# A change to a kernel

A Trainium2 kernel in raw Bass. Each change is traced through the code before it is run; then its result is given, and at the end why.

## The reference

~~~python
import numpy as np
import jax
import jax.numpy as jnp
def _softmax(x, axis=-1):
    return jax.nn.softmax(x, axis=axis)
def _gelu(x):
    return jax.nn.gelu(x, approximate=True)
def _silu(x):
    return jax.nn.silu(x)
def _sigmoid(x):
    return jax.nn.sigmoid(x)
def _layernorm(x, axis=-1, eps=1e-05):
    m = jnp.mean(x, axis=axis, keepdims=True)
    v = jnp.var(x, axis=axis, keepdims=True)
    return (x - m) / jnp.sqrt(v + eps)
def _scatter_add(tgt, idx, src, axis=0):
    return tgt.at[idx].add(src)
def _segment_sum(src, seg, n):
    return jax.ops.segment_sum(src, seg, n)
kernel_name = 'mk_prb_d1_jaxref_r8_5eaeaf'
def setup_inputs(seed: int=0):
    np.random.seed(seed)
    _w = jnp.asarray
    def _L0_attn_setup():
        import jax, jax.numpy as jnp
        import numpy as np
        B, L, D_MODEL = (2, 128, 256)
        D_INNER, D_STATE, D_CONV, DT_RANK = (512, 16, 4, 128)
        def _scan_op(c1, c2):
            a1, b1 = c1
            a2, b2 = c2
            return (a1 * a2, a2 * b1 + b2)
        key = jax.random.key(seed)
        ks = jax.random.split(key, 12)
        s_in = 1.0 / np.sqrt(D_MODEL)
        s_xp = 1.0 / np.sqrt(D_INNER)
        hidden_states = jax.random.normal(ks[0], (B, L, D_MODEL), dtype=jnp.float32)
        in_proj_w = jax.random.uniform(ks[1], (2 * D_INNER, D_MODEL), minval=-s_in, maxval=s_in)
        conv_w = jax.random.uniform(ks[2], (D_INNER, D_CONV), minval=-0.5, maxval=0.5)
        conv_b = jax.random.uniform(ks[3], (D_INNER,), minval=-0.5, maxval=0.5)
        x_proj_w = jax.random.uniform(ks[4], (DT_RANK + 2 * D_STATE, D_INNER), minval=-s_xp, maxval=s_xp)
        dt_std = DT_RANK ** (-0.5)
        dt_proj_w = jax.random.uniform(ks[5], (D_INNER, DT_RANK), minval=-dt_std, maxval=dt_std)
        dt = jnp.exp(jax.random.uniform(ks[6], (D_INNER,)) * (np.log(0.1) - np.log(0.001)) + np.log(0.001))
        dt = jnp.clip(dt, 0.0001)
        dt_proj_b = dt + jnp.log(-jnp.expm1(-dt))
        A_log = jnp.log(jnp.tile(jnp.arange(1, D_STATE + 1, dtype=jnp.float32), (D_INNER, 1)))
        D = jnp.ones((D_INNER,), dtype=jnp.float32)
        out_proj_w = jax.random.uniform(ks[7], (D_MODEL, D_INNER), minval=-s_xp, maxval=s_xp)
        return {'hidden_states': hidden_states, 'in_proj_w': in_proj_w, 'conv_w': conv_w, 'conv_b': conv_b, 'x_proj_w': x_proj_w, 'dt_proj_w': dt_proj_w, 'dt_proj_b': dt_proj_b, 'A_log': A_log, 'D': D, 'out_proj_w': out_proj_w}
    _L0_attn_in = _L0_attn_setup()
    def _L0_ffn_setup():
        import jax, jax.numpy as jnp
        import numpy as np
        NUM_EXPERTS = 64
        TOP_K = 8
        HIDDEN = 256
        INTER = 128
        key = jax.random.key(seed)
        k1, k2, k3, k4 = jax.random.split(key, 4)
        scale = 1.0 / np.sqrt(HIDDEN)
        hidden_states = jax.random.normal(k1, (4, 256, HIDDEN), dtype=jnp.float32)
        gate_w = jax.random.normal(k2, (NUM_EXPERTS, HIDDEN), dtype=jnp.float32) * scale
        w13 = jax.random.normal(k3, (NUM_EXPERTS, 2 * INTER, HIDDEN), dtype=jnp.float32) * scale
        w2 = jax.random.normal(k4, (NUM_EXPERTS, HIDDEN, INTER), dtype=jnp.float32) * (1.0 / np.sqrt(INTER))
        return {'hidden_states': hidden_states, 'gate_w': gate_w, 'w13': w13, 'w2': w2}
    _L0_ffn_in = _L0_ffn_setup()
    _d = {'L0_attn_hidden_states': _L0_attn_in['hidden_states'], 'L0_attn_in_proj_w': _L0_attn_in['in_proj_w'], 'L0_attn_conv_w': _L0_attn_in['conv_w'], 'L0_attn_conv_b': _L0_attn_in['conv_b'], 'L0_attn_x_proj_w': _L0_attn_in['x_proj_w'], 'L0_attn_dt_proj_w': _L0_attn_in['dt_proj_w'], 'L0_attn_dt_proj_b': _L0_attn_in['dt_proj_b'], 'L0_attn_A_log': _L0_attn_in['A_log'], 'L0_attn_D': _L0_attn_in['D'], 'L0_attn_out_proj_w': _L0_attn_in['out_proj_w'], 'L0_ffn_gate_w': _L0_ffn_in['gate_w'], 'L0_ffn_w13': _L0_ffn_in['w13'], 'L0_ffn_w2': _L0_ffn_in['w2']}
    _x0 = _d['L0_attn_hidden_states']
    _d['L0_attn_hidden_states'] = jax.random.normal(jax.random.fold_in(jax.random.key(seed), 1), (2, 512, 256), dtype=_x0.dtype)
    del _x0
    return _d
def reference(L0_attn_hidden_states, L0_attn_in_proj_w, L0_attn_conv_w, L0_attn_conv_b, L0_attn_x_proj_w, L0_attn_dt_proj_w, L0_attn_dt_proj_b, L0_attn_A_log, L0_attn_D, L0_attn_out_proj_w, L0_ffn_gate_w, L0_ffn_w13, L0_ffn_w2):
    def _L0_attn_ref(hidden_states, in_proj_w, conv_w, conv_b, x_proj_w, dt_proj_w, dt_proj_b, A_log, D, out_proj_w):
        import jax, jax.numpy as jnp
        import numpy as np
        B, L, D_MODEL = (2, 128, 256)
        D_INNER, D_STATE, D_CONV, DT_RANK = (512, 16, 4, 128)
        def _scan_op(c1, c2):
            a1, b1 = c1
            a2, b2 = c2
            return (a1 * a2, a2 * b1 + b2)
        d_inner = conv_w.shape[0]
        d_conv = conv_w.shape[1]
        d_state = A_log.shape[1]
        dt_rank = dt_proj_w.shape[1]
        xz = jnp.einsum('bld,ed->ble', hidden_states, in_proj_w)
        x, z = jnp.split(xz, 2, axis=-1)
        x_t = x.transpose(0, 2, 1)
        kern = conv_w[:, None, :]
        x_c = jax.lax.conv_general_dilated(x_t, kern, window_strides=(1,), padding=[(d_conv - 1, 0)], feature_group_count=d_inner)
        x = (x_c + conv_b[None, :, None]).transpose(0, 2, 1)
        x = jax.nn.silu(x)
        x_dbl = jnp.einsum('bld,ed->ble', x, x_proj_w)
        dt = x_dbl[..., :dt_rank]
        Bm = x_dbl[..., dt_rank:dt_rank + d_state]
        Cm = x_dbl[..., dt_rank + d_state:]
        dt = jnp.einsum('blr,dr->bld', dt, dt_proj_w) + dt_proj_b
        dt = jax.nn.softplus(dt + dt_proj_b)
        A = -jnp.exp(A_log)
        deltaA = jnp.exp(dt[..., None] * A)
        deltaB_u = dt[..., None] * Bm[:, :, None, :] * x[..., None]
        _, states = jax.lax.associative_scan(_scan_op, (deltaA, deltaB_u), axis=1)
        y = jnp.sum(states * Cm[:, :, None, :], axis=-1) + x * D
        y = y * z
        return jnp.einsum('bld,ed->ble', y, out_proj_w)
    def _L0_ffn_ref(hidden_states, gate_w, w13, w2):
        import jax, jax.numpy as jnp
        import numpy as np
        NUM_EXPERTS = 64
        TOP_K = 8
        HIDDEN = 256
        INTER = 128
        orig_shape = hidden_states.shape
        x = hidden_states.reshape(-1, HIDDEN)
        logits = jnp.einsum('th,eh->te', x, gate_w)
        probs = jax.nn.softmax(logits, axis=-1)
        topk_w, topk_idx = jax.lax.top_k(probs, TOP_K)
        combine = (jax.nn.one_hot(topk_idx, NUM_EXPERTS, dtype=x.dtype) * topk_w[..., None]).sum(axis=1)
        def step(acc, inp):
            w13_e, w2_e, c = inp
            g = x @ w13_e[:INTER].T
            u = x @ w13_e[INTER:].T
            h = jax.nn.silu(g) * u
            o = h @ w2_e.T
            return (acc + c[:, None] * o, None)
        out0 = jnp.zeros_like(x)
        out, _ = jax.lax.scan(step, out0, (w13, w2, combine.T))
        return out.reshape(orig_shape)
    x = L0_attn_hidden_states
    xn = _layernorm(x, axis=-1)
    x = x + _L0_attn_ref(xn, L0_attn_in_proj_w, L0_attn_conv_w, L0_attn_conv_b, L0_attn_x_proj_w, L0_attn_dt_proj_w, L0_attn_dt_proj_b, L0_attn_A_log, L0_attn_D, L0_attn_out_proj_w) + _L0_ffn_ref(xn, L0_ffn_gate_w, L0_ffn_w13, L0_ffn_w2)
    return x
_drawn_inputs = setup_inputs
def setup_inputs(seed=0):
    import zlib
    import numpy as np
    out = dict(_drawn_inputs(seed))
    spreads = {'L0_attn_D': (1.0, 0.6)}
    factors = {'L0_attn_x_proj_w': 8.0,
     'L0_attn_dt_proj_w': 8.0,
     'L0_attn_dt_proj_b': 8.0,
     'L0_attn_A_log': 8.0}
    for name, (base, spread) in spreads.items():
        noise = np.random.default_rng([zlib.crc32(name.encode()), seed]).standard_normal(out[name].shape)
        drawn = base * np.exp(spread * noise) if base else spread * noise
        out[name] = jnp.asarray(drawn.astype(out[name].dtype))
    for name, factor in factors.items():
        out[name] = (out[name] * factor).astype(out[name].dtype)
    return out
~~~

## The kernel

This version passes the check below. Parts that the changes do not touch are left out, as marked.

~~~python
from contextlib import ExitStack
import concourse.bass as bass
from concourse import mybir
F32 = mybir.dt.float32
BF16 = mybir.dt.bfloat16
I32 = mybir.dt.int32
U32 = mybir.dt.uint32
ALU = mybir.AluOpType
ACT = mybir.ActivationFunctionType
AX = mybir.AxisListType
P = 128
B, L, DM = 2, 512, 256
DI, NS, DC, R = 512, 16, 4, 128
E, K, INTER = 64, 8, 128
T = B * L
NT = T // P
KD = DM // P
DT = DI // P
G = B * DT
UNITS = G * NS
TILES = T * K // P + E
WGU = KD * 2 * INTER
WCOL = WGU + DM
PAIRS = TILES // 2
LAG = 4
EPS = 1e-5
C = 2
CW, CB, DTB, DSKIP, ALOG, NPAR = 0, DC, DC + 1, DC + 2, DC + 3, DC + 3 + NS
assert UNITS == P and TILES == 128 and NT == G and L == 512 and DM == 2 * P and 2 * INTER == DM
def program(nc, x, w_in, par, w_x, w_dt, w_out, w_gate, w_moe, out, bc_dram, slot_x, slot_y):
    with ExitStack() as ctx:
        def sb(name, shape, dt=F32):
            return ctx.enter_context(nc.sbuf_tensor(name, shape, dt))
        def sem(name):
            return ctx.enter_context(nc.semaphore(name))
# ... lines 36 to 49 left out
        wx = sb("wx", [P, DT, R + 3 * 2 * NS])
        parts = sb("parts", [3 * 2 * NS, L], BF16)
        pick = sb("pick", [3 * 2 * NS, 2 * NS], BF16)
        wdt = sb("wdt", [P, DI])
        wout = sb("wout", [P, DT, DM])
        wgate = sb("wgate", [P, KD, E])
        ident = sb("ident", [P, P])
# ... lines 57 to 90 left out
        PS = [ctx.enter_context(nc.psum_tensor(f"bank{i}", [P, 512], F32)) for i in range(8)]
        xT = xw[:, 0].rearrange("p (k t) -> p k t", k=KD)
        win = xw[:, 1].rearrange("p (k e) -> p k e", k=KD)
        zeros = bc[:, 0:2].rearrange("p a b l -> p (a b l)")
# ... lines 95 to 106 left out
        hps = [hp[:], mask[:].rearrange("p t e -> p (t e)")]
# ... lines 108 to 111 left out
        hc_first = whole + [wdt[:], xg[:, 0].rearrange("p j d -> p (j d)"), xg[:, 1].rearrange("p j d -> p (j d)"),
                            wx[:].rearrange("p t n -> p (t n)")[:, 0:L]] + [
            f[:].rearrange("p t e -> p (t e)") for f in (mask, prob, key)] + [hp[:], hc[:, 0], hc[:, 1]]
# ... lines 115 to 119 left out
                dt_sb[:, 0:DT].rearrange("p g l -> p (g l)").rearrange("p (k d) -> p k d", k=K),
                dtu[:, 0:DT].rearrange("p g l -> p (g l)").rearrange("p (k d) -> p k d", k=K)]
        room = xw[:].rearrange("p a b -> p (a b)")
        w_buf = [room[:, i * WCOL:(i + 1) * WCOL] for i in range(4)] + [wring[:, i] for i in range(4)]
        x_buf = [xg[:].rearrange("p a j d -> p (a j) d"), room[:, 4 * WCOL:4 * WCOL + 4 * DM].rearrange("p (j d) -> p j d", j=4)]
        Y_ACC, ROW, H, XT, GU, YT = PS[0], [PS[1], PS[2]], PS[3], PS[4], [PS[5], PS[6]], PS[7]
        def dA_light(n):
            return ROW[n % 2][:] if n % NS else dA[:, 0]
        OUT = [PS[i][:, 0:DM] for i in (4, 5, 6, 7, 1, 2, 4, 5)]
        ld_x, ld_x1, ld_gate, ld_in, ld_par, ld_wx, ld_wdt, ld_wout = map(
            sem, "ld_x ld_x1 ld_gate ld_in ld_par ld_wx ld_wdt ld_wout".split())
        consts, zset = sem("consts"), sem("zset")
        zeroed = sem("zeroed")
        ln, sd_ready = sem("ln"), sem("sd_ready")
        xt_ps, xt_ready = sem("xt_ps"), sem("xt_ready")
        pe_r, rt, ac_r = sem("pe_r"), sem("rt"), sem("ac_r")
        paired, ids = sem("paired"), sem("ids")
        in_ps, in_ready, in_tap = sem("in_ps"), sem("in_ready"), sem("in_tap")
        conv = [sem(f"conv{d}") for d in range(DT)]
        u_ready = sem("u_ready")
        bc_ps, bc_row, bc_st = map(sem, "bc_ps bc_row bc_st".split())
        bc_ld = [sem(f"bc_ld{q}") for q in range(NS // 4)]
        split, picked = sem("split"), sem("picked")
        row_ps = [sem("row_ps0"), sem("row_ps1")]
        row_ok = [sem("row_ok0"), sem("row_ok1")]
        dr_ps, dr_ready = sem("dr_ps"), sem("dr_ready")
        dt_ps, dt_abs, dt_max = sem("dt_ps"), sem("dt_abs"), sem("dt_max")
        sp_x, sp_s, sp_c, sp_ln, sp_v, a_exp, small = map(sem, "sp_x sp_s sp_c sp_ln sp_v a_exp small".split())
        scat, ld_res = sem("scat"), sem("ld_res")
        dA_ok, dbu_ok, dbv_ok, scan_ok, hc_ok, hp_ok, acc_ok, y_out, yz_ok = map(
            sem, "dA_ok dbu_ok dbv_ok scan_ok hc_ok hp_ok acc_ok y_out yz_ok".split())
        xg_ld = [sem(f"xg_ld{i}") for i in range(2)]
        w_ld = [sem(f"w_ld{i}") for i in range(8)]
        y_st = [sem("y_st0"), sem("y_st1")]
        t_ok, xc_ok, gu_ok, th_ok, gt_ok, hh_ok, ye_ok, yc_ok = map(
            sem, "t_ok xc_ok gu_ok th_ok gt_ok hh_ok ye_ok yc_ok".split())
        tick = sem("tick")
        g_ld = [sem(f"g_ld{i}") for i in range(4)]
        z_ps, z_ok, c8_eq, c8_pr, c8_ok = map(sem, "z_ps z_ok c8_eq c8_pr c8_ok".split())
        dg_ok, cb_ok, cb_out, o_ps, fin, o_st = map(sem, "dg_ok cb_ok cb_out o_ps fin o_st".split())
        x_t = x.rearrange("(t p) d -> p t d", p=P)
        out_t = out.rearrange("(t p) d -> p t d", p=P)
        slot_x_t = slot_x.rearrange("(i p j) d -> i p j d", j=4, p=P)
        slot_y_t = slot_y.rearrange("(i p a j) d -> i a p j d", a=2, j=2, p=P)
        bc_v = bc_dram.rearrange("(c n) l -> c n l", c=2)
        CONSTS = 6
        RT_SUB, RT_PROB, RT_MAX, RT_REP, RT_MASK = 2, 5, 5 + NT, 5 + 2 * NT, 6 + 2 * NT
        RT_CUM0, RT_CUM, RT_NT, RT_BASE, RT_UPTO, RT_POS, RT_CMP, RT_KEY = range(RT_MASK + 1, RT_MASK + 9)
        RT_K8 = RT_KEY + NT
        RT_SLOT, RT_SLOT1, RT_TILE = RT_K8 + 1, RT_K8 + 2, RT_K8 + 3
        SP_STEPS = 3
        G1, GH, G2, G3 = 1, DT - 1, G - 2, G - 1
        QG = NS // 2
        RING, PART = 8, 4
        LIGHT = 3 * QG // 2
        V_HEAVY, V_LAST = (GH - G1) * LIGHT, (GH - G1) * LIGHT + 2 * QG
        assert V_LAST + (G2 - GH - 1) * LIGHT == PAIRS
        ZERO_DMAS = 16
        Z_BANK = [PS[i] for i in (0, 1, 2, 3, 1, 2, 4, 5)]
        PROJ = {9: (4, 0), 11: (4, 1), 13: (5, 0), 15: (5, 1), 17: (6, 0), 19: (6, 1), 21: (7, 0), 23: (7, 1),
                25: (6, 2), 27: (7, 2), 29: (4, 2), 30: (5, 2)}
        block = ctx.enter_context(nc.Block())
        def at(t, i):
            return t[:, bass.ds(i, 1)].rearrange("p a l -> p (a l)")
        @block.sync
        def _(sp):
            sp.dma_start(x_sb[:, 0:NT // 2], x_t[:, 0:NT // 2]).then_inc(ld_x, 16)
            sp.dma_start(x_sb[:, NT // 2:NT], x_t[:, NT // 2:NT]).then_inc(ld_x1, 16)
            sp.dma_start(wgate[:], w_gate.rearrange("(k p) e -> p k e", p=P)).then_inc(ld_gate, 16)
            sp.dma_start(win, w_in.rearrange("(k p) e -> p k e", p=P)).then_inc(ld_in, 16)
            sp.dma_start(pars[:], par.rearrange("(t p) n -> p t n", p=P)).then_inc(ld_par, 16)
            sp.wait_ge(zset, 1)
            n = TILES * P // ZERO_DMAS
            for i in range(ZERO_DMAS):
                sp.dma_start(slot_x[i * n:(i + 1) * n].rearrange("(p r) d -> p (r d)", p=P), zeros).then_inc(zeroed, 16)
                if i == 0:
                    sp.dma_start(wx[:], w_x.rearrange("(t p) n -> p t n", p=P)).then_inc(ld_wx, 16)
                    sp.dma_start(wdt[:], w_dt).then_inc(ld_wdt, 16)
            sp.dma_start(wout[:], w_out.rearrange("(t p) n -> p t n", p=P)).then_inc(ld_wout, 16)
            sp.wait_ge(bc_row, 1)
            sp.dma_start(bc_dram, bcs[0:2 * NS, 0]).then_inc(bc_st, 16)
            sp.wait_ge(bc_st, 16)
            sp.wait_ge(zeroed, 16 * ZERO_DMAS)
            sp.wait_ge(rt, RT_CUM)
            for q in range(NS // 4):
                for c in range(2):
                    sp.dma_start(bc[:, 4 * q:4 * q + 4, c], bc_v[c, 4 * q:4 * q + 4].partition_broadcast(P)).then_inc(bc_ld[q], 16)
            sp.wait_ge(ids, 1)
            for j in range(2):
                sp.sem_inc(y_st[j], 16)
            for j in (6, 7):
                sp.sem_inc(w_ld[j], 16)
            def load_w(p, i):
                both = sp.value_load(pair_e[0:1, bass.ds(p, 1)], min_val=0, max_val=E * E - 1)
                for j, e in enumerate((both & (E - 1), (both >> 6).with_bounds(min_val=0, max_val=E - 1))):
                    sp.dma_start(w_buf[2 * i + j], w_moe[bass.ds(e, 1)].rearrange("a p n -> p (a n)")).then_inc(w_ld[2 * i + j], 16)
            def load_x(o, i):
                sp.dma_start(x_buf[i], slot_x_t[bass.ds(o, 1)].rearrange("a p j d -> p (a j) d")).then_inc(xg_ld[i], 16)
            def store_y(o, j):
                sp.dma_start(slot_y_t[bass.ds(o, 1), j].rearrange("a p j d -> p (a j) d"), ysb[:, j]).then_inc(y_st[j], 16)
# ... lines 220 to 222 left out
            sp.wait_ge(scat, 16 * NT * K)
            sp.wait_ge(acc_ok, 3 * PART + C)
            for i in range(2):
                load_x(i, i)
            def steps(O, last=False):
                for i in range(4):
                    p = 4 * O + i
                    if not last and i % 2:
                        sp.wait_ge(t_ok, p + 1)
                        load_x(2 * O + i // 2 + 2, i // 2)
                    if not last or i < 2:
                        sp.wait_ge(ye_ok, p + 1 + C)
                        load_w(p + 2, (i + 2) % 4)
                    sp.wait_ge(yc_ok, p + 1 + C)
                    store_y(2 * O + i // 2, i % 2)
# ... lines 238 to 255 left out
        def _(pool):
            nc.gpsimd.memset(zeros, 0.0).then_inc(zset, 1)
            nc.gpsimd.memset(ones[:], 1.0).then_inc(consts, 1)
            nc.gpsimd.memset(xpad[:, :, :, 0:DC - 1], 0.0).then_inc(consts, 1)
            nc.gpsimd.iota(thr[:], [[P, 8]], base=0, channel_multiplier=0,
                           allow_small_or_imprecise_dtypes=True).then_inc(consts, 1)
            nc.gpsimd.iota(tau[:], [[1, TILES]], base=0, channel_multiplier=0,
                           allow_small_or_imprecise_dtypes=True).then_inc(consts, 1)
            pool.wait_ge(consts, 4)
            nc.gpsimd.affine_select(out=ident[:], in_=ones[:], compare_op=ALU.is_equal, fill=0.0, base=0,
                                    pattern=[[-1, P]], channel_multiplier=1).then_inc(consts, 1)
            nc.gpsimd.affine_select(out=tri[:], in_=ones[0:E, 0:E], compare_op=ALU.is_gt, fill=0.0, base=0,
                                    pattern=[[1, E]], channel_multiplier=-1).then_inc(consts, 1)
            pool.wait_ge(consts, CONSTS)
            pool.wait_ge(rt, RT_SLOT)
            pool.wait_ge(zeroed, 16 * ZERO_DMAS)
            for t in range(NT):
                for k in range(K):
                    pool.indirect_dma_start(
                        slot_x, bass.IndirectOffsetOnAxis(ap=slot[:, t * K + k:t * K + k + 1], axis=0),
                        x_sb[:, t, :], None).then_inc(scat, 16)
            def spread_u(g, n, j):
                pool.wait_ge(scan_ok, g * NS + n + C - 1)
                pool.sem_inc(tick, 1)
                nc.gpsimd.tensor_tensor(dbu[:, j], at(dtu, g), bc[:, bass.ds(n, 1), 0].rearrange(
                    "p a l -> p (a l)"), ALU.mult).then_inc(dbu_ok, 1)
            def add_pair(r, j):
                pool.wait_ge(hc_ok, G1 * NS + 2 * r + 2 + C)
                pool.wait_ge(acc_ok, G1 * NS + 2 * r - 2 + C)
                nc.gpsimd.tensor_tensor(hps[j], hc[:, 0], hc[:, 1], ALU.add).then_inc(hp_ok, 1)
            def pairs(g, q):
                for i in range(2):
                    for j in range(2):
                        spread_u(g, 4 * q + 2 * i + j, j)
                    add_pair((g - G1) * QG + 2 * q + i - 1, 1 - i)
            with pool.Fori(G1, DT) as g:
                with pool.Fori(0, QG // 2) as q:
                    pairs(g, q)
            pool.wait_ge(row_ok[0], NS + 1)
            with pool.Fori(DT, G2) as g:
                with pool.Fori(0, QG // 2) as q:
                    pairs(g, q)
            add_pair((G2 - G1) * QG - 1, 1)
            for j in range(2):
                pool.wait_ge(y_st[j], 16 * (PAIRS // 2 + 1) + 16)
            pool.wait_ge(z_ps, G)
            pool.wait_ge(dA_ok, DT * NS)
            pool.wait_ge(dbu_ok, (DT - 1) * NS)
            pool.wait_ge(dbv_ok, NS)
            for t in range(NT):
                if t >= 4:
                    pool.wait_ge(cb_ok, K * (t - 2))
                for k in range(K):
                    pool.indirect_dma_start(
# ... lines 310 to 312 left out
        def _(dve):
            def conv_block(d):
                dve.wait_ge(in_ready, 2 * d + 2)
                dve.wait_ge(in_tap, 2 * d + 2)
                for j in range(DC - 1):
                    if j:
                        dve.wait_ge(conv[d], j)
                    nc.vector.scalar_tensor_tensor(u[:, :, d], xpad[:, :, d, j:j + L], pars[:, d, CW + j:CW + j + 1],
                                                   u[:, :, d], ALU.mult, ALU.add).then_inc(conv[d], 1)
            for t in range(NT):
                if t % (NT // 2) == 0:
# ... lines 324 to 328 left out
            dve.wait_ge(ln, 2 * NT)
            nc.vector.tensor_scalar(ve[:], mv[:, :, 1], EPS, None, ALU.add).then_inc(ln, 1)
            dve.wait_ge(sd_ready, 1)
            nc.vector.reciprocal(rstd[:], sd[:]).then_inc(ln, 1)
# ... lines 333 to 344 left out
            dve.wait_ge(ac_r, 1)
            nc.vector.tensor_reduce(sm[:], prob[:], AX.X, ALU.add).then_inc(rt, 1)
            dve.wait_ge(rt, 3)
            nc.vector.reciprocal(rs[:], sm[:]).then_inc(rt, 1)
# ... lines 349 to 356 left out
            dve.wait_ge(rt, RT_REP)
            nc.vector.tensor_scalar(mask[:], mask[:], 0.0, None, ALU.is_lt).then_inc(rt, 1)
            dve.wait_ge(ld_par, 16)
            dve.wait_ge(consts, CONSTS)
            conv_block(0)
            dve.wait_ge(pe_r, 2)
            dve.wait_ge(zset, 1)
            zrow = zeros[0:E, 0:512]
            nc.vector.tensor_tensor_scan(cum[:, 0:512], zrow, PS[5][0:E, :], 0.0, ALU.add, ALU.add).then_inc(rt, 1)
            dve.wait_ge(rt, RT_CUM0)
            nc.vector.tensor_tensor_scan(cum[:, 512:1024], zrow, PS[6][0:E, :], cum[:, 511:512], ALU.add, ALU.add).then_inc(rt, 1)
            dve.wait_ge(rt, RT_CUM)
            nc.vector.tensor_scalar(n_junk[:], thr[:], cum[:, T - 1:T], None, ALU.is_lt, ALU.add,
                                    accum_out=n_tile[:]).then_inc(rt, 1)
            dve.wait_ge(pe_r, 3)
            nc.vector.tensor_scalar(base[:], PS[4][0:E, 0:1], float(P), None, ALU.mult).then_inc(rt, 1)
            dve.wait_ge(rt, RT_NT)
            nc.vector.tensor_tensor(upto[:], PS[4][0:E, 0:1], n_tile[:], ALU.add).then_inc(rt, 1)
            dve.wait_ge(rt, RT_BASE)
            nc.vector.tensor_scalar(cum, cum, base[:], None, ALU.add).then_inc(rt, 1)
            dve.wait_ge(rt, RT_UPTO)
            nc.vector.tensor_scalar(cmp, tau[:], upto[:], None, ALU.is_ge).then_inc(rt, 1)
            dve.wait_ge(pe_r, 4)
            nc.vector.tensor_tensor(key[:].rearrange("p t e -> p (t e)"), mask[:].rearrange("p t e -> p (t e)"),
# ... lines 381 to 387 left out
            for i, first in enumerate((-1.0, float(LAG * P - 1))):
                nc.vector.tensor_scalar(both[i], k8f, first, None, ALU.add).then_inc(paired, 1)
            for i in range(2):
                dve.wait_ge(paired, 2 if i == 0 else 4)
                nc.vector.tensor_scalar(half[:, i], both[i], 7, 3, ALU.logical_shift_right, ALU.bitwise_and).then_inc(paired, 1)
                nc.vector.tensor_scalar(place[:, i], both[i], P - 1, 2, ALU.bitwise_and, ALU.logical_shift_left).then_inc(paired, 1)
# ... lines 394 to 410 left out
            def pick_key(t):
                nc.vector.tensor_tensor(picks, key[:, t:t + 2].unsqueeze(2).broadcast_to([P, 2, K, E]),
                                        k8[:, t:t + 2].unsqueeze(3).broadcast_to([P, 2, K, E]), ALU.is_equal).then_inc(c8_eq, 1)
            def pick_prob(t):
                dve.wait_ge(c8_eq, t // 2 + 1)
                nc.vector.tensor_tensor(picks, picks, prob[:, t:t + 2].unsqueeze(2).broadcast_to([P, 2, K, E]),
                                        ALU.mult).then_inc(c8_pr, 1)
            def weigh(t):
                dve.wait_ge(c8_pr, t // 2 + 1)
                nc.vector.tensor_reduce(c8[:, t:t + 2], picks, AX.X, ALU.add).then_inc(c8_ok, 1)
# ... lines 421 to 427 left out
            for b in range(B):
                nc.vector.tensor_scalar(a_neg[:, b * DT:(b + 1) * DT], a_pos[:], -1.0, None, ALU.mult).then_inc(small, 1)
                nc.vector.tensor_copy(d_col[:, b * DT:(b + 1) * DT], pars[:, :, DSKIP:DSKIP + 1]).then_inc(small, 1)
            nc.vector.tensor_scalar(dtb2[:], pars[:, :, DTB:DTB + 1], 2.0, None, ALU.mult).then_inc(small, 1)
            dve.wait_ge(small, 5)
            dve.wait_ge(picked, 1)
            nc.vector.tensor_tensor(pick[:], pick[:], ident[0:3 * 2 * NS, 2 * 2 * NS:3 * 2 * NS], ALU.add).then_inc(picked, 1)
            dve.wait_ge(split, 1)
            nc.vector.tensor_tensor(rest[0:3 * 2 * NS], PS[3][0:3 * 2 * NS, :], parts[:], ALU.subtract).then_inc(split, 1)
            dve.wait_ge(split, 2)
            for i in range(1, 3):
                lo = slice(i * 2 * NS, (i + 1) * 2 * NS)
                nc.vector.tensor_copy(parts[lo], rest[lo]).then_inc(split, 1)
            dve.wait_ge(split, 4)
            nc.vector.tensor_tensor(parts[lo], rest[lo], parts[lo], ALU.subtract).then_inc(split, 1)
            def over_zero(g):
                dve.wait_ge(dt_abs, g + 1)
                nc.vector.tensor_scalar(dt_sb[:, g], PS[4 + g % 4][:], dtb2[:, g % DT], 0.0, ALU.add, ALU.max).then_inc(dt_max, 1)
            def plus_one(g):
                dve.wait_ge(sp_x, g + 1)
                nc.vector.tensor_scalar(sp_l[:, g], sp_e[g], 1.0, None, ALU.add).then_inc(sp_s, 1)
            def rounded(g):
                dve.wait_ge(sp_s, g + 1)
                nc.vector.scalar_tensor_tensor(sp_e[g], sp_l[:, g], -1.0, sp_e[g], ALU.add, ALU.subtract).then_inc(sp_c, 1)
            def softplus(g):
                dve.wait_ge(sp_ln, g + 1)
                nc.vector.tensor_tensor(sp_l[:, g], sp_l[:, g], sp_e[g], ALU.subtract).then_inc(sp_v, 1)
                dve.wait_ge(sp_v, SP_STEPS * g + 1)
                nc.vector.tensor_tensor(dt_sb[:, g], dt_sb[:, g], sp_l[:, g], ALU.add).then_inc(sp_v, 1)
                dve.wait_ge(sp_v, SP_STEPS * g + 2)
                nc.vector.tensor_tensor(dtu[:, g], dt_sb[:, g], u_g[:, g], ALU.mult).then_inc(sp_v, 1)
# ... lines 459 to 481 left out
            def spread_u(g, n, j):
                dve.wait_ge(scan_ok, g * NS + n + C - 1)
                nc.vector.tensor_tensor(dbu[:, j], at(dtu, g), bc[:, bass.ds(n, 1), 0].rearrange("p a l -> p (a l)"),
                                        ALU.mult).then_inc(dbv_ok, 1)
            def scan(g, n, j, fall=None):
                s = g * NS + n
                dve.wait_ge(dA_ok, s + 1)
                dve.wait_ge(hc_ok, s + C)
                nc.vector.tensor_tensor_scan(H[:], dA[:, j] if fall is None else fall, dbu[:, j], 0.0, ALU.mult, ALU.add).then_inc(scan_ok, 1)
            def times_c(g, n, j, ring=None):
                s = g * NS + n
                dve.wait_ge(scan_ok, s + C + 1)
                nc.vector.tensor_tensor(ring[n % len(ring)] if ring else hc[:, j], H[:], bc[:, bass.ds(n, 1), 1].rearrange("p a l -> p (a l)"),
                                        ALU.mult).then_inc(hc_ok, 1)
            def finish_group(g):
                dve.wait_ge(acc_ok, (g + 1) * NS + C)
                nc.vector.scalar_tensor_tensor(at(u_g, g), at(u_g, g), at(d_col, g), Y_ACC[:], ALU.mult, ALU.add).then_inc(y_out, 1)
                dve.wait_ge(y_out, g + 2)
                nc.vector.tensor_tensor(at(u_g, g), at(u_g, g), at(z_sb, g), ALU.mult).then_inc(yz_ok, 1)
            def hidden(p, i):
                bank = GU[1 - i]
                dve.wait_ge(th_ok, p + 1)
                nc.vector.scalar_tensor_tensor(gt[:], th[:], 1.0, bank[:, 0:2 * INTER], ALU.add, ALU.mult).then_inc(gt_ok, 1)
                dve.wait_ge(ye_ok, p + C)
                dve.wait_ge(gt_ok, p + 1)
                nc.vector.scalar_tensor_tensor(hh[:, 2 - 2 * i:4 - 2 * i].rearrange("p a i -> p (a i)"), gt[:], 0.5,
                                               bank[:, 2 * INTER:4 * INTER], ALU.mult, ALU.mult).then_inc(hh_ok, 1)
            def pair0(g, q, count, ring, after=None):
                for j in range(2):
                    n = 2 * q + j
                    if n % PART == 0 and g and (n >= RING or g == G3):
                        dve.wait_ge(acc_ok, g * NS + n - RING + PART + C)
                    dve.wait_ge(dbv_ok, count + n + 1)
                    scan(g, n, j)
                    if j == 0 or after is None:
                        spread_u(g, n + 1, 1 - j)
                    elif len(after):
                        spread_u(after[0], 0, 0)
                    times_c(g, n, j, ring)
# ... lines 521 to 529 left out
            def light(g, p):
                for c in range(QG // 2):
                    for k in range(4):
                        n = 4 * c + k
                        dve.wait_ge(dbu_ok, (g - G1) * NS + n + 1)
                        scan(g, n, k % 2, dA_light(n))
                        if k in (0, 3):
                            hidden(p + 3 * c + (0 if k == 0 else 2), (3 * c + (0 if k == 0 else 2)) % 2)
                        if k % 2 == 0:
                            dve.wait_ge(hp_ok, (g - G1) * QG + n // 2 + 1)
                        times_c(g, n, k % 2)
                        if k == 1:
                            hidden(p + 3 * c + 1, (3 * c + 1) % 2)
                            if c == 0:
                                finish_group(g - 1)
            def row_c(m):
                dve.wait_ge(row_ps[1], m + 1)
                dve.wait_ge(hc_ok, (DT - 1) * NS + m + 1 + C)
                nc.vector.tensor_copy(bc[:, bass.ds(m, 1), 1].rearrange("p a l -> p (a l)"), ROW[1][:]).then_inc(row_ok[1], 1)
            def heavy(q, rows):
                for j in range(2):
                    n = 2 * q + j
                    dve.wait_ge(dbu_ok, (GH - G1) * NS + n + 1)
                    scan(GH, n, j)
                    hidden(V_HEAVY + n, j)
                    if j == 0:
                        dve.wait_ge(hp_ok, (GH - G1) * QG + q + 1)
                    times_c(GH, n, j)
                    if rows:
                        row_c(n - 2)
            dve.wait_ge(acc_ok, 3 * PART + C)
            dve.wait_ge(z_ok, G)
            with dve.Fori(G1, GH) as g:
                light(g, (g - G1) * LIGHT)
            heavy(0, False)
            finish_group(GH - 1)
            with dve.Fori(1, QG) as q:
                heavy(q, True)
            for m in range(NS - 2, NS):
                row_c(m)
            dve.wait_ge(row_ok[1], NS + 1)
            with dve.Fori(GH + 1, G2) as g:
                light(g, (g - GH - 1) * LIGHT + V_LAST)
            hidden(PAIRS, 0)
            spread_u(G2, 0, 0)
            dve.wait_ge(hp_ok, (G2 - G1) * QG + 1)
            dve.wait_ge(t_ok, PAIRS)
            dve.wait_ge(ye_ok, PAIRS + 2 + C)
            pair0(G2, 0, NS, hc_end)
# ... lines 579 to 591 left out
            for k in range(K):
                if k:
                    dve.wait_ge(fin, k)
                nc.vector.scalar_tensor_tensor(x_sb[:, t], rows[t % 4][:, k], c8[:, t, k:k + 1], x_sb[:, t],
                                               ALU.mult, ALU.add).then_inc(fin, 1)
            dve.wait_ge(fin, K)
            dve.wait_ge(o_ps, 4)
            nc.vector.tensor_tensor(x_sb[:, t], x_sb[:, t], OUT[t], ALU.add).then_inc(fin, 1)
        @block.scalar
        def _(act):
# ... lines 602 to 619 left out
            for b in range(B):
# ... lines 621 to 623 left out
                else:
                    nc.scalar.copy(parts[:], PS[3][0:3 * 2 * NS, :]).then_inc(split, 1)
            for b in range(B):
                act.wait_ge(dr_ps, b + 1)
                nc.scalar.copy(dtr[:, b], PS[b][:]).then_inc(dr_ready, 1)
            def keep_z(g):
                act.wait_ge(z_ps, g + 1)
                nc.scalar.copy(z_sb[:, g], Z_BANK[g][:]).then_inc(z_ok, 1)
# ... lines 632 to 643 left out
            for s_ in (xc_ok, yc_ok):
                act.sem_inc(s_, C)
            def decay(g, n, j, fall=None):
                act.wait_ge(scan_ok, g * NS + n + C - 1)
                act.sem_inc(tick, 1)
                nc.scalar.activation(dA[:, j] if fall is None else fall, at(dt_sb, g), ACT.Exp, scale=a_neg[:, bass.ds(g, 1), bass.ds(n, 1)].rearrange(
                    "p a l -> p (a l)")).then_inc(dA_ok, 1)
            for n in range(NS):
                decay(0, n, n % 2)
                if 11 <= n < 15:
                    keep_z(n - 7)
            def take_x(p, i):
                act.wait_ge(t_ok, p + 1)
                act.wait_ge(gu_ok, p + C)
                nc.scalar.copy(xTs[:, i].rearrange("p b d -> p (b d)"), XT[:]).then_inc(xc_ok, 1)
            def tanh(p, i):
                act.wait_ge(gu_ok, p + C + 1)
                act.wait_ge(hh_ok, p + C)
                nc.scalar.activation(th[:], GU[1 - i][:, 0:2 * INTER], ACT.Tanh, scale=0.5).then_inc(th_ok, 1)
            def take_y(p, i, half):
                act.wait_ge(ye_ok, p + C + 1)
                act.wait_ge(y_st[i], half * 16 + 16)
                nc.scalar.copy(ysb[:, i].rearrange("p b d -> p (b d)"), YT[:]).then_inc(yc_ok, 1)
            def row_b(m):
                act.wait_ge(row_ps[0], m + 1)
                act.wait_ge(dbu_ok, (DT - 1 - G1) * NS + m + 1)
                act.sem_inc(tick, 1)
                nc.scalar.copy(bc[:, bass.ds(m, 1), 0].rearrange("p a l -> p (a l)"), ROW[0][:]).then_inc(row_ok[0], 1)
            def light(g, p, half):
                for m in range(LIGHT):
                    n = m // 3 * 4
                    take_x(p + m, m % 2)
                    if m % 3 == 0:
                        decay(g, n + 1, 1, dA_light(n + 1))
                    tanh(p + m, m % 2)
                    if m % 3 == 0:
                        decay(g, n + 2, 0, dA_light(n + 2))
                    elif m % 3 == 1:
                        decay(g, n + 3, 1, dA_light(n + 3))
                    else:
                        decay(g + (n + 4) // NS, (n + 4) % NS, 0, dA_light(n + 4))
                    take_y(p + m, m % 2, half + m // 2)
            def heavy(q, rows, after=None):
                for j in range(2):
                    n = 2 * q + j
                    take_x(V_HEAVY + n, j)
                    if j == 0:
                        decay(GH, n + 1, 1)
                    else:
                        decay(*(after or (GH, n + 1)), 0)
                    tanh(V_HEAVY + n, j)
                    take_y(V_HEAVY + n, j, V_HEAVY // 2 + q)
                    if rows:
                        row_b(n - 2)
# ... lines 698 to 719 left out
            def output(t):
                nc.scalar.copy(x_sb[:, t], OUT[t]).then_inc(cb_out, 1)
            for t in range(NT - 1):
                for i in range(4):
# ... lines 724 to 729 left out
                    for k in (2 * i, 2 * i + 1):
                        if t:
                            act.wait_ge(cb_ok, (t - 1) * K + k + 1)
                        nc.scalar.activation(diag[:, t % 2 * K + k], ident[:], ACT.Copy, scale=c8[:, t, k:k + 1]).then_inc(dg_ok, 1)
            for t in range(4, NT - 1):
                act.wait_ge(o_ps, t - 3)
                output(t)
        @block.tensor
        def _(pe):
# ... lines 739 to 754 left out
            def project_in(i):
                d, b = i // B, i % B
                if i >= 4:
                    pe.wait_ge(in_tap, i - 3)
                for k in range(KD):
                    mm = nc.tensor.matmul(PS[i % 4][:], win[:, k, d * P:(d + 1) * P], xT[:, k, b * L:(b + 1) * L],
                                          start=(k == 0), stop=(k == KD - 1))
                mm.then_inc(in_ps, 1)
# ... lines 763 to 769 left out
            pe.wait_ge(rt, RT_NT)
            nc.tensor.matmul(PS[4][0:E, 0:1], tri[:], n_tile[:], start=True, stop=True).then_inc(pe_r, 1)
            project_in(5)
            pe.wait_ge(rt, RT_POS)
# ... lines 774 to 776 left out
            pe.wait_ge(rt, RT_CMP)
            nc.tensor.matmul(PS[4][0:1, P:P + TILES], ones[0:E, 0:1], cmp, start=True, stop=True).then_inc(pe_r, 1)
            project_in(6)
            project_in(7)
            pe.wait_ge(ld_wx, 16)
            pe.wait_ge(in_tap, G)
            for k in range(DT):
# ... lines 784 to 788 left out
                for b in range(B):
                    mm = nc.tensor.matmul(PS[b][:], wx[:, k, 0:R], u[:, b, k], start=(k == 0), stop=(k == DT - 1))
                    if k == DT - 1:
                        mm.then_inc(dr_ps, 1)
            pe.wait_ge(ld_wdt, 16)
            pe.wait_ge(rt, RT_TILE)
            def project_dt(g):
                pe.wait_ge(dr_ready, g // DT + 1)
                if g >= 4:
                    pe.wait_ge(dt_max, g - 3)
                nc.tensor.matmul(PS[4 + g % 4][:], wdt[:, g % DT * P:(g % DT + 1) * P], dtr[:, g // DT],
                                 start=True, stop=True).then_inc(dt_ps, 1)
            def project_z(g):
                d, b = g % DT, g // DT
                if g == 2:
                    pe.wait_ge(bc_row, 1)
                if g == 3:
                    pe.wait_ge(split, 2)
                if 4 <= g < 6:
                    pe.wait_ge(z_ok, g - 2)
# ... lines 809 to 825 left out
            for s_ in (gu_ok, acc_ok, ye_ok):
                pe.sem_inc(s_, C)
            pe.sem_inc(cb_ok, K)
            for c in range(2):
                pe.sem_inc(row_ok[c], 1)
            def sum_states(g, n, ring, count):
                pe.wait_ge(hc_ok, g * NS + n + C + 1)
                if n == 0:
                    pe.wait_ge(y_out, g + 1)
                mm = nc.tensor.matmul(Y_ACC[:], ident[:], ring[n % len(ring)], start=(n == 0), stop=True, skip_group_check=True)
                if count:
                    mm.then_inc(acc_ok, count)
            for n in range(NS - 2):
                sum_states(0, n, hc_first, PART if n % PART == PART - 1 else 2 if n == NS - 3 else 0)
            pe.wait_ge(z_ok, G)
            def fetch(O, i):
                p = 4 * O + i
                pe.wait_ge(xg_ld[i // 2], O * 16 + 16)
                pe.wait_ge(xc_ok, p + C)
                for j in range(2):
                    for k in range(KD):
                        mm = nc.tensor.transpose(XT[:, (2 * j + k) * P:(2 * j + k + 1) * P],
                                                 x_buf[i // 2][:, 2 * (i % 2) + j, k * P:(k + 1) * P], ident[:])
                mm.then_inc(t_ok, 1)
            def gate_up(O, i):
                p = 4 * O + i
                pe.wait_ge(hh_ok, p + C - 1)
                for j in range(2):
                    w = (2 * i + 6) % 8 + j
                    pe.wait_ge(w_ld[w], O * 16 + 16)
                    for half in range(2):
                        for k in range(KD):
                            mm = nc.tensor.matmul(GU[1 - i % 2][:, (2 * half + j) * P:(2 * half + j + 1) * P],
                                                  w_buf[w][:, k * 2 * P + half * P:k * 2 * P + (half + 1) * P],
                                                  xTs[:, 1 - i % 2, j, k * P:(k + 1) * P], start=(k == 0), stop=(k == KD - 1))
                mm.then_inc(gu_ok, 1)
            def down(O, i):
                p = 4 * O + i
                pe.wait_ge(hh_ok, p + C)
                pe.wait_ge(yc_ok, p + C)
                for j in range(2):
                    mm = nc.tensor.matmul(YT[:, j * DM:(j + 1) * DM], hh[:, 2 * (i % 2) + j],
                                          w_buf[(2 * i + 4) % 8 + j][:, WGU:], start=True, stop=True)
                mm.then_inc(ye_ok, 1)
            def step(O, i):
                fetch(O, i)
                gate_up(O, i)
                down(O, i)
            def sum_pair(r, j, g=None):
                pe.wait_ge(hp_ok, r + 2)
                if g is not None:
                    pe.wait_ge(y_out, g + 1)
                nc.tensor.matmul(Y_ACC[:], ident[:], hps[j], start=(g is not None), stop=True,
                                 skip_group_check=True).then_inc(acc_ok, 2)
            def row(c, m):
                pe.wait_ge(row_ok[c], m + 1)
                nc.tensor.matmul(ROW[c][:], pick[:, bass.ds(c * NS + m, 1)].broadcast_to([3 * 2 * NS, P]), parts[:],
                                 start=True, stop=True).then_inc(row_ps[c], 1)
            def light(g, O):
                for m in range(LIGHT):
                    step(O + m // 4, m % 4)
                    if m % 3 != 1:
                        k = m // 3 * 2 + m % 3 // 2
                        sum_pair((g - G1) * QG + k - 1, (k + 1) % 2, g if k == 1 else None)
            def heavy(o, begin):
                for i in range(4):
                    q = 2 * o + i // 2
                    step(V_HEAVY // 4 + o, i)
                    if i % 2 == 0:
                        sum_pair((GH - G1) * QG + q - 1, (i // 2 + 1) % 2, GH if begin and i else None)
                    if i > 1 or not begin:
                        for c in range(2):
                            row(c, 2 * q + i % 2 - 2)
            with pe.Fori(G1, GH) as g:
                light(g, (g - G1) * (LIGHT // 4))
            heavy(0, True)
            with pe.Fori(1, QG // 2) as o:
                heavy(o, False)
            for m in range(NS - 2, NS):
                row(0, m)
                row(1, m)
            with pe.Fori(GH + 1, G2) as g:
                light(g, (g - GH - 1) * (LIGHT // 4) + V_LAST // 4)
            pe.wait_ge(xc_ok, PAIRS + C)
            gate_up(PAIRS // 4, 0)
            down(PAIRS // 4, 0)
            sum_pair((G2 - G1) * QG - 1, 1)
            down(PAIRS // 4, 1)
            def combine(t, ks):
                if ks[0] == 0:
                    nc.tensor.matmul(OUT[t], ident[:], x_sb[:, t], start=False, stop=False)
                    pe.wait_ge(g_ld[t % 4], (t // 4 + 1) * 16 * K)
                for k in ks:
                    pe.wait_ge(dg_ok, t * K + k + 1)
                    nc.tensor.matmul(OUT[t], diag[:, t % 2 * K + k], rows[t % 4][:, k], start=False,
                                     stop=(k == K - 1 and t < 4)).then_inc(cb_ok, 1)
            def project_out(t, k):
                b, c = t // (L // P), t % (L // P)
                return nc.tensor.matmul(OUT[t], u[:, b, k, c * P:(c + 1) * P], wout[:, k], start=(k == 0),
                                        stop=(k == DT - 1 and t >= 4))
            pe.wait_ge(ld_wout, 16)
            pe.wait_ge(yz_ok, DT)
            pe.wait_ge(hh_ok, PAIRS + 1 + C)
            for n in range(NS // 2):
# ... lines 930 to 935 left out
            for s in range(NS // 2, 2 * NS):
# ... lines 937 to 939 left out
                if s in PROJ:
                    t, k = PROJ[s]
                    pe.wait_ge(yz_ok, DT + k + 1)
                    if k == 0:
                        if t >= 6:
# ... lines 945 to 948 left out
            combine(NT - 2, range(K))
            pe.wait_ge(yz_ok, G)
            for t in range(4, NT):
                project_out(t, DT - 1).then_inc(o_ps, 1)
def kernel(**inputs):
# ... lines 954 to 960 left out
    w_x = a["L0_attn_x_proj_w"].T
# ... lines 962 to 971 left out
    args = [nc.dram_tensor(k, v.shape, F32, kind="ExternalInput").ap() for k, v in arrays.items()]
    out = nc.dram_tensor("out", (T, DM), F32, kind="ExternalOutput").ap()
    bc_dram = nc.dram_tensor("bc_dram", (2 * NS, L), F32).ap()
    slot_x = nc.dram_tensor("slot_x", (TILES * P, DM), F32).ap()
    slot_y = nc.dram_tensor("slot_y", ((TILES + LAG) * P, DM), F32).ap()
# ... lines 977 to 980 left out
~~~

## The check

Each version is built for the chip and then run in the instruction-level simulator with its race detector on. The run must end, and the outputs must be finite and agree with the reference within bounds. A version can fail by a data race, a semaphore race, a deadlock, NaN or inf, wrong values, a read of memory that it has not written, or a refusal by the build. The simulator fills memory that was never written with NaN and refuses most reads of bytes that still belong to an earlier tile. The race detector takes semaphore waits and drains, with what follows from them, as order. Queue order serves between TensorE's matmuls and transposes, except in the row-tile case below; on another engine it does not order a compute instruction's write after an earlier compute instruction's read, whatever the distance. It also counts as data races, when nothing orders them, two engines on one PSUM bank and 32-partition quadrant, reads included; two matmuls from different row tiles of one tiling mode into one bank and quadrant; and two Pool instructions in which different Q7 cores both read or both write the same 16 partitions, the cores being counted from each operand's start partition. A wait on an engine's compute instruction covers its earlier compute instructions. Most reads of SBUF or PSUM bytes last written under another tensor's name are refused, padding included.

## Change 1, to the kernel above

~~~diff
--- before.py
+++ after.py
@@ -129,7 +129,6 @@
         ld_x, ld_x1, ld_gate, ld_in, ld_par, ld_wx, ld_wdt, ld_wout = map(
             sem, "ld_x ld_x1 ld_gate ld_in ld_par ld_wx ld_wdt ld_wout".split())
         consts, zset = sem("consts"), sem("zset")
-        zeroed = sem("zeroed")
         ln, sd_ready = sem("ln"), sem("sd_ready")
         xt_ps, xt_ready = sem("xt_ps"), sem("xt_ready")
         pe_r, rt, ac_r = sem("pe_r"), sem("rt"), sem("ac_r")
@@ -174,7 +173,6 @@
         LIGHT = 3 * QG // 2
         V_HEAVY, V_LAST = (GH - G1) * LIGHT, (GH - G1) * LIGHT + 2 * QG
         assert V_LAST + (G2 - GH - 1) * LIGHT == PAIRS
-        ZERO_DMAS = 16
         Z_BANK = [PS[i] for i in (0, 1, 2, 3, 1, 2, 4, 5)]
         PROJ = {9: (4, 0), 11: (4, 1), 13: (5, 0), 15: (5, 1), 17: (6, 0), 19: (6, 1), 21: (7, 0), 23: (7, 1),
                 25: (6, 2), 27: (7, 2), 29: (4, 2), 30: (5, 2)}
@@ -188,18 +186,12 @@
             sp.dma_start(wgate[:], w_gate.rearrange("(k p) e -> p k e", p=P)).then_inc(ld_gate, 16)
             sp.dma_start(win, w_in.rearrange("(k p) e -> p k e", p=P)).then_inc(ld_in, 16)
             sp.dma_start(pars[:], par.rearrange("(t p) n -> p t n", p=P)).then_inc(ld_par, 16)
-            sp.wait_ge(zset, 1)
-            n = TILES * P // ZERO_DMAS
-            for i in range(ZERO_DMAS):
-                sp.dma_start(slot_x[i * n:(i + 1) * n].rearrange("(p r) d -> p (r d)", p=P), zeros).then_inc(zeroed, 16)
-                if i == 0:
-                    sp.dma_start(wx[:], w_x.rearrange("(t p) n -> p t n", p=P)).then_inc(ld_wx, 16)
-                    sp.dma_start(wdt[:], w_dt).then_inc(ld_wdt, 16)
+            sp.dma_start(wx[:], w_x.rearrange("(t p) n -> p t n", p=P)).then_inc(ld_wx, 16)
+            sp.dma_start(wdt[:], w_dt).then_inc(ld_wdt, 16)
             sp.dma_start(wout[:], w_out.rearrange("(t p) n -> p t n", p=P)).then_inc(ld_wout, 16)
             sp.wait_ge(bc_row, 1)
             sp.dma_start(bc_dram, bcs[0:2 * NS, 0]).then_inc(bc_st, 16)
             sp.wait_ge(bc_st, 16)
-            sp.wait_ge(zeroed, 16 * ZERO_DMAS)
             sp.wait_ge(rt, RT_CUM)
             for q in range(NS // 4):
                 for c in range(2):
@@ -268,7 +260,6 @@
                                     pattern=[[1, E]], channel_multiplier=-1).then_inc(consts, 1)
             pool.wait_ge(consts, CONSTS)
             pool.wait_ge(rt, RT_SLOT)
-            pool.wait_ge(zeroed, 16 * ZERO_DMAS)
             for t in range(NT):
                 for k in range(K):
                     pool.indirect_dma_start(
~~~

### Trace

1. The diff, hunk by hunk.
   - Hunk 1 deletes the semaphore `zeroed`.
   - Hunk 2 deletes the constant `ZERO_DMAS`.
   - Hunk 3, on SP, deletes `sp.wait_ge(zset, 1)`, the sixteen DMAs that copied `zeros` into `slot_x`, and `sp.wait_ge(zeroed, 16 * ZERO_DMAS)` before the `bc` loads. The loads of `wx` and `wdt` stay, now unconditional.
   - Hunk 4, on Pool, deletes the `zeroed` wait before the scatters into `slot_x`.

2. Do the deleted names leave a dangling use? The printed uses of `zeroed` and `ZERO_DMAS` are all in the diff. The left-out ranges cannot be read, so nothing is claimed of them. The local `n` in the SP body served only the deleted loop among the printed lines. No printed line breaks.

3. Does `zset` still work? Pool does `nc.gpsimd.memset(zeros, 0.0).then_inc(zset, 1)`. The remaining printed waiter is DVE's `dve.wait_ge(zset, 1)` before the two scans that read `zrow`. One increment, one threshold: the semaphore is sound.

4. Can the `bc` loads now overwrite `zeros` too early? `zeros` is `bc[:, 0:2]`, and for q=0 SP writes `bc[:, 0:4, c]`, which covers those bytes. The earlier accesses were the memset, the zeroing DMAs and the scans. The zeroing DMAs are gone, so the deleted wait has nothing of theirs to protect.
   - For the scans: NT=8, so `RT_MASK` = 6+16 = 22, `RT_CUM0` = 23, `RT_CUM` = 24. DVE waits for `RT_CUM0` after the first scan and for `RT_CUM` after the second, which increments `rt`. SP keeps `sp.wait_ge(rt, RT_CUM)` ahead of the loads, so both reads of `zrow` are complete.
   - For the memset: DVE waited on `zset` before those scans, so SP's wait on `rt` carries the memset with it. This closes on `sp.wait_ge(rt, RT_CUM)`.

5. Does issuing `wx` and `wdt` earlier collide with anything? Both have their own tensors. Their printed readers wait: `pe.wait_ge(ld_wx, 16)` and `pe.wait_ge(ld_wdt, 16)`. The reuse of `wdt` and of a part of `wx` in `hc_first` comes in the states phase, after the projections; the moved loads only land sooner. Each keeps a single increment of 16. No fault.

6. Do the scatters lose an order they need? Each writes rows of `slot_x` from `x_sb[:, t, :]` at the indices in `slot`. Pool keeps `pool.wait_ge(rt, RT_SLOT)`, which covers the indices. The `zeroed` wait ordered the scatter after the zero fill in DRAM, and that fill no longer exists. SP keeps `sp.wait_ge(scat, 16 * NT * K)` = 16·64 = 1024 before the first `load_x`, so every scatter has landed before a row is read. No race on `slot_x` follows.

7. Who now writes the bytes of `slot_x`? `slot_x` is a fresh DRAM tensor of `TILES * P` = 128·128 = 16384 rows of 256 fp32. The only printed writers left are the 8·8 = 64 indirect DMAs, one row per partition: 64·128 = 8192 rows at most. At least 8192 rows, half of the tensor, have no writer. This does not depend on the routing: even with every index distinct, 8192 rows is the ceiling.

8. Does anything read the unwritten rows? `slot_x_t` is `slot_x.rearrange("(i p j) d -> i p j d", j=4, p=P)`: 16384/512 = 32 blocks of 512 whole rows. `load_x(o, i)` copies one full block, with no mask or index by row.
   - First trips: `load_x(0, 0)` and `load_x(1, 1)` read rows 0–511 and 512–1023.
   - Middle: in `steps(O)` at i=1 the load is `load_x(2*O + 2, 0)`, at i=3 `load_x(2*O + 3, 1)`; for O=7 these are blocks 16 and 17.
   - Last: PAIRS = 64 and each block feeds two pairs, so 32 blocks are consumed. With `dve.wait_ge(t_ok, PAIRS)` all 64 fetches take place, so blocks up to 31 are read.
   All 16384 rows are therefore loaded, the 8192 or more unwritten ones among them.

9. Could the first block escape? Each expert occupies whole tiles of 128 rows (`n_tile` counts thresholds 0, 128, … below the expert's total, and `base` is the tile prefix times P). An expert whose count is no multiple of 128 leaves padding rows. A load into block 0 very likely meets padding, and some load meets it for certain by step 7's count.

10. Is the padding harmless to the values, so that only the read matters? Down the chain, a token's column in GU, `th`, `gt` and `hh` stays its own, and `down` gives its own row of YT; the combine gathers by slot, so padding outputs would not be chosen. But `fetch` first sends the loaded rows through `nc.tensor.transpose(... ident[:])`. The Trainium skill (TensorE page) describes this as a matmul mode with `out = in.T @ identity`; taken as arithmetic, NaN times the zeros of the identity would reach every token of that 128-row block, taken as data movement it would stay in its rows. Either way NaN enters XT, `xTs`, GU and the Tanh. The argument that padding is never gathered does not excuse the load itself, which comes before all of these.

11. Weighing. The waits that went with the fill close without a race, and no semaphore count or wait cycle is disturbed. The fault is that `load_x` reads `slot_x` rows that nothing has written, certain on every schedule by 8192 written against 16384 read. The check lists a read of memory not written as a failure; NaN in the expert path is the same fault seen later, and is the runner-up label. The forecast is a refused read of never-written DRAM at one of the first `load_x` DMAs.

Verdict before the run: it reads memory that it has not written, or goes out of bounds (chance of passing: 5 in 100).

### Result

The version produced NaN or inf.

~~~text
NonfiniteError: slot_x has 56832 nan elements, 43.359375%
~~~

## Why change 1 failed

Another version passed the same check. Against the failing version (the hunks that bear on the fault; 8 others are left out):

~~~diff
--- before.py
+++ after.py
@@ -129,6 +129,7 @@
         ld_x, ld_x1, ld_gate, ld_in, ld_par, ld_wx, ld_wdt, ld_wout = map(
             sem, "ld_x ld_x1 ld_gate ld_in ld_par ld_wx ld_wdt ld_wout".split())
         consts, zset = sem("consts"), sem("zset")
+        zeroed = sem("zeroed")
         ln, sd_ready = sem("ln"), sem("sd_ready")
         xt_ps, xt_ready = sem("xt_ps"), sem("xt_ready")
         pe_r, rt, ac_r = sem("pe_r"), sem("rt"), sem("ac_r")
@@ -173,6 +174,7 @@
         LIGHT = 3 * QG // 2
         V_HEAVY, V_LAST = (GH - G1) * LIGHT, (GH - G1) * LIGHT + 2 * QG
         assert V_LAST + (G2 - GH - 1) * LIGHT == PAIRS
+        ZERO_DMAS = 16
         Z_BANK = [PS[i] for i in (0, 1, 2, 3, 1, 2, 4, 5)]
         PROJ = {9: (4, 0), 11: (4, 1), 13: (5, 0), 15: (5, 1), 17: (6, 0), 19: (6, 1), 21: (7, 0), 23: (7, 1),
                 25: (6, 2), 27: (7, 2), 29: (4, 2), 30: (5, 2)}
@@ -186,12 +188,18 @@
             sp.dma_start(wgate[:], w_gate.rearrange("(k p) e -> p k e", p=P)).then_inc(ld_gate, 16)
             sp.dma_start(win, w_in.rearrange("(k p) e -> p k e", p=P)).then_inc(ld_in, 16)
             sp.dma_start(pars[:], par.rearrange("(t p) n -> p t n", p=P)).then_inc(ld_par, 16)
-            sp.dma_start(wx[:], w_x.rearrange("(t p) n -> p t n", p=P)).then_inc(ld_wx, 16)
-            sp.dma_start(wdt[:], w_dt).then_inc(ld_wdt, 16)
+            sp.wait_ge(zset, 1)
+            n = TILES * P // ZERO_DMAS
+            for i in range(ZERO_DMAS):
+                sp.dma_start(slot_x[i * n:(i + 1) * n].rearrange("(p r) d -> p (r d)", p=P), zeros).then_inc(zeroed, 16)
+                if i == 0:
+                    sp.dma_start(wx[:], w_x.rearrange("(t p) n -> p t n", p=P)).then_inc(ld_wx, 16)
+                    sp.dma_start(wdt[:], w_dt).then_inc(ld_wdt, 16)
             sp.dma_start(wout[:], w_out.rearrange("(t p) n -> p t n", p=P)).then_inc(ld_wout, 16)
             sp.wait_ge(bc_row, 1)
             sp.dma_start(bc_dram, bcs[0:2 * NS, 0]).then_inc(bc_st, 16)
             sp.wait_ge(bc_st, 16)
+            sp.wait_ge(zeroed, 16 * ZERO_DMAS)
             sp.wait_ge(rt, RT_CUM)
             for q in range(NS // 4):
                 for c in range(2):
@@ -260,6 +268,7 @@
                                     pattern=[[1, E]], channel_multiplier=-1).then_inc(consts, 1)
             pool.wait_ge(consts, CONSTS)
             pool.wait_ge(rt, RT_SLOT)
+            pool.wait_ge(zeroed, 16 * ZERO_DMAS)
             for t in range(NT):
                 for k in range(K):
                     pool.indirect_dma_start(
~~~

The message's two numbers fix the read: 56832 / 0.43359375 = 131072 elements = 512 rows × 256 columns. That is one block of `slot_x_t`, read by `load_x` through `slot_x_t[bass.ds(o, 1)]`. Of its 512 rows, 56832 / 256 = 222 hold NaN; the other 290 were scattered. The block is not named; likely the first, `load_x(0, 0)`.

Order: SP no longer fills `slot_x`. Pool's NT·K = 64 indirect DMAs write at most 64·128 = 8192 of 16384 rows. SP waits on `scat`, then copies whole blocks, expert padding included, and the simulator's NaN fill comes along. The rule, that unwritten memory holds NaN, comes from the check; the message confirms it.

The repair restores `zeroed`, `ZERO_DMAS` and the sixteen copies of `zeros`, with Pool's wait before the scatters and SP's before `bc` overwrites `zeros`. This cures the fault: the padding has a writer, ordered ahead of the scatters. The eight left-out hunks are not printed, so nothing is said of them.

On a chip the padding would hold old DRAM contents. Whether a stale NaN stays in its row through the PE transpose, and whether padding is ever gathered, neither a skill page nor a printed line settles. Not run.

The trace in hindsight. The cause was right: steps 7 and 8 decided it, with 8192 rows at most written against 16384 loaded in blocks of 512; the message's 131072 elements match one such block. One wording was false. Step 11: "a refused read of never-written DRAM"; the message is a NonfiniteError on NaN elements, the kind of failure that step 11 held as runner-up, though step 11 placed it later, in the expert path, and the message names `slot_x` itself. Step 9 guessed that block 0 meets padding; 222 NaN rows in one block fit that, but the block is not named. Step 10's doubt about NaN in the transpose stays open, since the run stopped at the load. Step 8's claim that every block is loaded leans on loops partly left out, through `dve.wait_ge(t_ok, PAIRS)`. The trace named no second fault.

To carry over. When a change removes a zero fill before a scatter, count the rows the scatter can write against the rows later loads copy; padding that no result uses is still read.
